# A change to a kernel

A Trainium2 kernel in raw Bass. Each change is traced through the code before it is run; then its result is given, and at the end why.

## The inputs

From the reference program:

~~~python
kernel_name = 'mk_decoder_preln_d1_seqx_r2_07b9dd'
~~~

The reference program's inputs, by name, type and shape:

~~~text
x: float32 [2, 2048, 512]
ctx_1024: float32 [2, 154, 512]
L0_attn_w_qkv: float32 [512, 1536]
L0_attn_proj_matrix: float32 [16, 32, 128]
L0_attn_w_out: float32 [512, 512]
L0_attn_b_out: float32 [512]
L0_xattn_Wq: float32 [512, 512]
L0_xattn_bq: float32 [512]
L0_xattn_Wk: float32 [512, 512]
L0_xattn_bk: float32 [512]
L0_xattn_Wv: float32 [512, 512]
L0_xattn_bv: float32 [512]
L0_xattn_Wo: float32 [512, 512]
L0_xattn_bo: float32 [512]
L0_ffn_router_w: float32 [512, 8]
L0_ffn_w_gate: float32 [8, 512, 256]
L0_ffn_w_up: float32 [8, 512, 256]
L0_ffn_w_down: float32 [8, 256, 512]
L0_ffn_ws_gate: float32 [512, 512]
L0_ffn_ws_up: float32 [512, 512]
L0_ffn_ws_down: float32 [512, 512]
~~~

## The kernel

This version passes the check below. Parts that the changes do not touch are left out, as marked.

~~~python
import itertools
from contextlib import ExitStack
import concourse.bass as bass
import numpy as np
from concourse import mybir
F32 = mybir.dt.float32
F32R = mybir.dt.float32r
BF16 = mybir.dt.bfloat16
ALU = mybir.AluOpType
ACT = mybir.ActivationFunctionType
AX = mybir.AxisListType
P = 128
HI, LO = 0, 1
PASSES = ((HI, HI), (HI, LO), (LO, HI))
D = 512
C = D // P
H = 16
HD = D // H
HG = P // HD
G = H // HG
F = 128
TB = 512
TT = TB // P
# ... lines 24 to 29 stand in the diff
UNITS = E + 2
FT = FE // P
UNIT = 2 * C * FE + FT * D
MULS = 7
X3_SLOTS = 3
QSLOTS = 8
# ... lines 36 to 41 left out
    first = UNIT + n % X3_SLOTS * X3_PART
# ... lines 43 to 46 left out
def constants():
    ident = np.eye(P, dtype=np.float32)
    quad = np.arange(P) // HD
    key = np.arange(P) % HD
    mask = (quad[:, None] == np.arange(HG)).astype(np.float32)
    mask_keys = mask * (key < KREM)[:, None]
    one_col = np.zeros((P, G, HD), np.float32)
# ... lines 54 to 70 left out
def decoder_kernel(nc, a, out):
    NB = a["x"].shape[0]
    BLK = a["x"].shape[1] // TB
    NBLK = NB * BLK
# ... lines 75 to 77 left out
    q_dram = nc.dram_tensor("q_scratch", [NBLK, 2, HD, H * TB], F32).ap()
# ... lines 79 to 82 left out
    with ExitStack() as whole:
        ident = whole.enter_context(nc.sbuf_tensor("ident", [P, P], F32))
        half = whole.enter_context(nc.sbuf_tensor("half", [P, TT], F32))
        stage = whole.enter_context(nc.sbuf_tensor("stage", [P, 3 * C * D], F32))
# ... lines 87 to 92 stand in the diff
            f_w = linear.enter_context(nc.sbuf_tensor("f_w", [3 * HD, H, F], F32R))
            qk3 = linear.enter_context(nc.sbuf_tensor("qk3", [3 * HD, H, TB], F32R))
            q_in = [linear.enter_context(nc.semaphore(f"li_q_in{g}")) for g in range(G)]
            with nc.sbuf_tensor("w_kv", [P, 2, 2, C, D], F32R) as w_kv:
                pass
            qp = linear.enter_context(nc.sbuf_tensor("qp", [P, QSLOTS, TB], F32))
            with nc.sbuf_tensor("qp_rest", [P, H - QSLOTS, TB], F32) as qp_rest:
                pass
            wq = linear.enter_context(nc.sbuf_tensor("wq", [P, 2, C, D], F32R))
            def first_heads(h):
# ... lines 103 to 121 stand in the diff
    def __init__(self):
        self.sems = {}
def a_rows(stage, f, row, half):
    at = (2 * row + half) * 2 * P
    return unit_slot(stage, f)[:, at:at + 2 * P]
def load_group(sp, q_dram, b, g, q3, landed):
    cols = slice(g * HG * TB, (g + 1) * HG * TB)
    for r, part in enumerate((HI, LO, HI)):
        sp.dma_start(q3[r * HD:(r + 1) * HD].bitcast(F32).rearrange("p h t -> p (h t)")[:, cols],
                     q_dram[b, part][:, cols]).then_inc(landed, 16)
def project(nc, a, NBLK, BLK, x_blk, q_dram, ident, f_w, k3, q_in, q_out, kv_w, ks_w, w_kv, first_heads, half,
            stage):
    NB = NBLK // BLK
# ... lines 135 to 182 left out
    JOBS = [(0, "T", t) for t in range(TT)]
# ... lines 184 to 186 left out
    POS = {key: n for n, key in enumerate(JOBS)}
    ACT_AT, DVE_AT, n_act, n_dve = {}, {}, 0, 0
# ... lines 189 to 192 left out
    with ExitStack() as ctx:
        def sb(name, shape, dt=F32):
            return ctx.enter_context(nc.sbuf_tensor("pr_" + name, shape, dt))
        def sem(name):
            return ctx.enter_context(nc.semaphore("pr_" + name))
# ... lines 198 to 213 left out
        w_in, x_in = [sem(f"w_in{n}") for n in range(3)], sem("x_in")
        k3_in = [sem(f"k3_in{n}") for n in range(PARTS)]
        f_in, next_in, const_in, const_set = sem("f_in"), sem("next_in"), sem("const_in"), sem("const_set")
        zero_set = sem("zero_set")
        w_hi, w_lo, f_hi, f_lo = sem("w_hi"), sem("w_lo"), sem("f_hi"), sem("f_lo")
        filled, act_read, dve_read = sem("filled"), sem("act_read"), sem("dve_read")
# ... lines 220 to 223 left out
        def bank_of(key):
            return pj[POS[key] % BANKS]
# ... lines 226 to 235 left out
        with nc.Block() as block:
            @block.sync
            def _(sp):
                def load_x(m):
                    if m:
                        sp.wait_ge(filled, POS[(m - 1, "T", TT - 1)] + 1)
                    sp.dma_start(x[:], x_blk[m]).then_inc(x_in, 16)
                def queries_out(m, part):
                    sp.wait_ge(dve_read, DVE_AT[(m, "Q", 2 * part + 1)])
                    groups = slice(2 * part, 2 * part + 2)
                    for s in (HI, LO):
                        for j in range(HG):
                            sp.dma_start(q_dram[m, s].rearrange("d (g j t) -> d g j t", g=G, j=HG)[:, groups, j],
                                         kq[j * HD:(j + 1) * HD, s, groups].bitcast(F32)).then_inc(q_out[part], 16)
                def keys_out(m, part):
                    sp.wait_ge(dve_read, DVE_AT[(m, "K", 2 * part + 1)])
# ... lines 252 to 254 left out
                    for r, s in enumerate((HI, LO, HI)):
                        for j in range(HG):
                            sp.dma_start(k3[r * HD:(r + 1) * HD].rearrange("p (g j) t -> p g j t", j=HG)[:, groups, j]
                                         .bitcast(F32),
                                         kq[j * HD:(j + 1) * HD, s, groups].bitcast(F32)).then_inc(k3_in[part], 16)
                load_x(0)
                sp.dma_start(ident[:], a["ident"]).then_inc(const_in, 16)
# ... lines 262 to 264 left out
                sp.dma_start(kp[0:3 * HD, 0:G].rearrange("p a f -> p (a f)"), a["features3"]).then_inc(f_in, 16)
# ... lines 266 to 508 left out
            def _(pe):
                def bank_free(key):
# ... lines 511 to 513 left out
                    elif n >= 0:
                        pe.wait_ge(dve_read, DVE_AT[JOBS[n]])
                def piece(key, lo, hi):
# ... lines 517 to 542 left out
                    if hi == length(key):
                        mm.then_inc(filled, 1)
                def ready(key):
# ... lines 546 to 550 left out
                    elif kind != "KS":
                        if kind == ("Q" if m < LAST else "K") and key[2] == 0:
                            pe.wait_ge(dve_read, DVE_AT[(m, "T", TT - 1)])
                        if m == 0 and key[2] == 0:
                            pe.wait_ge(w_lo, "QKV".index(kind) + 1)
# ... lines 556 to 591 left out
                pe.wait_ge(const_in, 16)
# ... lines 593 to 615 left out
                            head(HG * (g - 1) + t)
                for t in range(TT):
                    head(HG * (G - 1) + t)
# ... lines 619 to 625 stand in the diff
        0: [("ND", 3), ("XQ", 0, 0, 12)],
        1: [("XQ", 1, 0, 12)],
        2: [("R", 0), ("R", 1), ("R", 2), ("R", 3), ("XQ", 2, 0, 12)],
# ... lines 629 to 637 left out
    JOBS = []
# ... lines 639 to 644 left out
    POS = {key: n for n, key in enumerate(JOBS)}
    with ExitStack() as ctx:
        def sb(name, shape, dt=F32):
            return ctx.enter_context(nc.sbuf_tensor("li_" + name, shape, dt))
        def sem(name):
            return ctx.enter_context(nc.semaphore("li_" + name))
# ... lines 651 to 671 left out
        const_in, next_in, spread_set = sem("const_in"), sem("next_in"), sem("spread_set")
        wo_hi, wo_lo, wq_hi, wq_lo = sem("wo_hi"), sem("wo_lo"), sem("wq_hi"), sem("wq_lo")
        x_in, x1_out = sem("x_in"), sem("x1_out")
        h_full, bent_set, exp_set, qp_set = sem("h_full"), sem("bent_set"), sem("exp_set"), sem("qp_set")
# ... lines 676 to 687 left out
        def bank_of(i, kind, n):
            return bank[POS[(i, kind, n)] % BANKS]
        def slot_free(engine, n):
            engine.wait_ge(num_full, n // HG + 1 if n < QSLOTS else (n + H - QSLOTS) // HG + 1)
# ... lines 692 to 695 left out
        with nc.Block() as block:
            @block.sync
            def _(sp):
                def load_q(b, g):
                    sp.wait_ge(h_full, H * (b - 2) + HG * (g + 1))
# ... lines 701 to 708 left out
                sp.dma_start(spread_raw.rearrange("p g n -> p (g n)"), a["spread"]).then_inc(const_in, 16)
                sp.dma_start(bq[:], a["bqT"]).then_inc(const_in, 16)
                sp.dma_start(bias[:], a["b_out"].broadcast_to([P, D])).then_inc(const_in, 16)
                sp.dma_start(x[:], x_blk[0]).then_inc(x_in, 16)
                def slot(i, s, ahead, now, behind):
# ... lines 714 to 718 left out
                        sp.wait_ge(o_taken, TT * (i + 1))
                        sp.dma_start(x1_dram[i], x[:].rearrange("p t d -> p (t d)")).then_inc(x1_out, 16)
                    if now and s == 7 and i + 1 < NBLK:
# ... lines 722 to 727 stand in the diff
                        for n, name in enumerate(("WkT", "WvT", "WoT")):
                            sp.dma_start(staged(stage, n), a[name].rearrange("(c p) n -> p c n", p=P)).then_inc(next_in, 16)
                turns(slot)
                sp.wait_ge(next_in, 48)
                sp.wait_ge(x1_out, 16 * NBLK)
            @block.gpsimd
            def _(pool):
                nc.gpsimd.memset(tiny[:], 1e-8).then_inc(tiny_set, 1)
                pool.wait_ge(tiny_set, 1)
                pool.wait_ge(const_in, 48)
                def add_bias(i, t):
                    if t == 0:
                        pool.wait_ge(x_in, 16 * (i + 1))
                    nc.gpsimd.tensor_tensor(x[:, t], x[:, t], bias[:], ALU.add).then_inc(xb_set, 1)
                def reciprocal_low(i, n):
                    cols = slice(n * TB // 2, (n + 1) * TB // 2)
                    pool.wait_ge(rec_hi, 2 * i + n + 1)
                    nc.gpsimd.tensor_tensor(rec[:, LO, cols], den[:, 1, cols], rec[:, HI, cols].bitcast(F32),
# ... lines 746 to 764 left out
            def _(act):
# ... lines 766 to 796 left out
                def query(m, g):
                    if m == 0 and g == 0:
                        act.wait_ge(const_in, 48)
# ... lines 800 to 804 left out
                def slot(i, s, ahead, now, behind):
                    if i == -1 and s == 0:
                        nc.scalar.copy(wo[:, HI], staged(stage, 1)).then_inc(wo_hi, 1)
                    for h in range(PER * s, PER * (s + 1) if ahead else 0):
# ... lines 809 to 814 left out
                        act.wait_ge(h_full, n + 1)
# ... lines 816 to 820 left out
                    if i == 0 and s == 3:
                        act.wait_ge(num_full, G)
                        nc.scalar.copy(wq[:, HI], staged(stage, 2)).then_inc(wq_hi, 1)
# ... lines 824 to 948 left out
            def _(pe):
# ... lines 950 to 954 left out
                def head(b, h):
# ... lines 956 to 960 left out
                    nc.tensor.matmul(h_bank[n % HBANKS][:], f_w[:, h], q3[:, h], start=True, stop=True).then_inc(h_full, 1)
                def attend_group(b, g):
                    n = G * b + g
                    if b:
                        pe.wait_ge(qp_set, H * (b - 1) + HG * (g + 1))
# ... lines 966 to 1035 left out
def attend_cross(nc, a, NB, BLK, x1_dram, xq_dram, x2_dram, x3_dram, xq_out, x2_out, x3_out, ident, half, stage, first):
    SU = HG + 1
    SLOTS = 2 * SU
    NBLK = NB * BLK
    QRING = 6
    K3 = 3 * HD
    ROWS = K3 + 1
    KW = P + KPAD
    PIECES = [[(t, j) for j in range(3)] for t in range(TT)] + [[(t, 3) for t in range(3)], [(3, 3)]]
    MU = len(PIECES)
    mx = lambda i, g: [(i, "MX", g, u) for u in range(MU)]
# ... lines 1047 to 1049 left out
        one = lambda kind, *ns: [(i - 1, kind, n) for n in ns] if i else []
# ... lines 1051 to 1061 left out
    JOBS = [key for i in range(NBLK) for key in turn_jobs(i, 2, 5)] + LAST_JOBS
    VECTOR_JOBS = [key for i in range(NBLK) for key in turn_jobs(i, 3, MU) if key[1] not in ("T", "MT")] + LAST_JOBS[:-TT]
    POS = {key: n for n, key in enumerate(JOBS)}
    BANKS, SBANKS = 3, 2
    ON_ACT = [n for n, key in enumerate(JOBS) if key[1] in ("T", "MT")]
    DVE_AT = {key: n + 1 for n, key in enumerate(VECTOR_JOBS)}
    ACT_AT = {JOBS[n]: at + 1 for at, n in enumerate(ON_ACT)}
    with ExitStack() as ctx:
        def sb(name, shape, dt=F32):
            return ctx.enter_context(nc.sbuf_tensor("cr_" + name, shape, dt))
        def sem(name):
            return ctx.enter_context(nc.semaphore("cr_" + name))
        wo = sb("wo", [P, 2, C, D], F32R)
        k_w = sb("k_w", [ROWS, NB, H, KW], F32R)
        v_w = sb("v_w", [P, NB, D])
        v_rem = sb("v_rem", [P, NB, G, HG, HD])
        one_col = sb("one_col", [P, G, HD])
# ... lines 1079 to 1081 left out
        q3 = sb("q3", [ROWS, QRING, HG, TB], F32R)
# ... lines 1083 to 1086 left out
        x = sb("x", [P, TT, D])
        x3 = sb("x3", [P, C, TB])
        den = sb("den", [P, 2, TB])
# ... lines 1090 to 1096 stand in the diff
        small = sb("small", [P, 2 * HG])
        stats = sb("stats", [P, TT, 6])
        mv = sb("mv", [P, TT, 2])
        rstd = sb("rstd", [P, TT])
        pause = sb("pause", [P, 1])
        bank = [ctx.enter_context(nc.psum_tensor(f"cr_bank{n}", [P, 512], F32)) for n in range(BANKS)]
        s_bank = [ctx.enter_context(nc.psum_tensor(f"cr_s_bank{n}", [P, 512], F32)) for n in range(SBANKS)]
# ... lines 1104 to 1110 stand in the diff
        q_in = [sem(f"q_in{n}") for n in range(QRING)]
        filled, dve_read, act_read, s_full, s_read = (sem("filled"), sem("dve_read"), sem("act_read"), sem("s_full"),
                                                      sem("s_read"))
# ... lines 1114 to 1119 left out
        wk, wv, wo_raw = [staged(stage, n) for n in range(3)]
        K_COLS = 2 * G * KW
        rough = (num[:].rearrange("p g t -> p (g t)"), stage[:, 2 * C * D:3 * C * D])
        k_nat = [t[:, 0:K_COLS].bitcast(F32R).rearrange("p (s g k) -> p s g k", s=2, g=G) for t in rough]
# ... lines 1124 to 1129 stand in the diff
            return (G * i + g) % QRING
        def first_sources():
            return [a_rows(stage, 0, 0, 0), a_rows(stage, 0, 0, 1)] + [first.sums[:, k] for k in range(4)] + \
                [a_rows(stage, 0, 1, 1)]
        with nc.Block() as block:
            @block.sync
            def _(sp):
                def load_context(b):
                    sp.dma_start(ctx_t[:], a["ctxT"][b].rearrange("(c p) n -> p c n", p=P)).then_inc(ctx_in, 16)
                def load_q(i, g):
# ... lines 1140 to 1142 left out
                    if i == NBLK - 1 and g == 0:
                        for landed in xq_out:
                            sp.wait_ge(landed, 32 * NBLK)
# ... lines 1146 to 1159 stand in the diff
                    sp.wait_ge(act_read, ACT_AT[(i, "T", TT - 1)])
                    sp.dma_start(x3_dram[i], x3[:].rearrange("p g t -> p (g t)")).then_inc(x3_out, 16)
                def load_x(i):
                    if i:
# ... lines 1164 to 1176 stand in the diff
                    sp.dma_start(dst.rearrange("p g n -> p (g n)"), a[src]).then_inc(late_in, 16)
                sp.dma_start(bias[:], a["bo"].broadcast_to([P, D])).then_inc(late_in, 16)
                load_q(1, 0)
                load_q(1, 1)
                load_x(0)
                for i in range(NBLK):
                    for n in (4 * i + 6, 4 * i + 7, 4 * i + 8, 4 * i + 9):
                        if n < G * NBLK:
                            load_q(n // G, n % G)
# ... lines 1186 to 1192 stand in the diff
                        for part in range(FT):
                            sp.dma_start(unit_slot(stage, part).rearrange("p (c n) -> p c n", n=P),
                                         unit_part(a["units"], 0, part)).then_inc(next_in, 16)
                        sp.dma_start(unit_slot(stage, FT), unit_part(a["units"], 0, FT)).then_inc(next_in, 16)
                        sp.wait_ge(v_set, 2 * NB)
                        sp.wait_ge(x3_out, 16 * 2)
                        for n in range(X3_SLOTS):
                            sp.dma_start(x3_slot(stage, n), x3_part(x3_dram, n)).then_inc(next_in, 16)
# ... lines 1201 to 1204 left out
                sp.dma_start(first.x_last[:], x3_part(x3_dram, X3_SLOTS)).then_inc(first.sems["x_in"], 16)
                sp.dma_start(first.r_raw[:], a["router"].rearrange("(c p) n -> p c n", p=P))\
                    .then_inc(first.sems["const_in"], 16)
                stores(NBLK - 1)
            @block.gpsimd
# ... lines 1210 to 1219 stand in the diff
                    cols = slice(n * TB // 2, (n + 1) * TB // 2)
                    pool.wait_ge(rec_hi, 2 * i + n + 1)
                    nc.gpsimd.tensor_tensor(rec[:, LO, cols], den[:, 1, cols], rec[:, HI, cols].bitcast(F32),
                                            ALU.subtract).then_inc(rec_set, 1)
                def add_bias(i, t):
                    if t == 0:
                        pool.wait_ge(x_in, 16 * (i + 1))
                    nc.gpsimd.tensor_tensor(x[:, t], x[:, t], bias[:], ALU.add).then_inc(xb_set, 1)
                def normalised_low(i):
                    for g in range(G):
                        pool.wait_ge(norm_hi, G * i + g + 1)
                        nc.gpsimd.tensor_tensor(u[:, LO, g], num[:, g], u[:, HI, g].bitcast(F32), ALU.subtract)\
# ... lines 1232 to 1235 left out
                def first_sums():
                    a11, a12, a21, a22 = [a_rows(stage, 0, row, part) for row in range(2) for part in range(2)]
                    s1, s2, s4, s3 = [first.sums[:, k] for k in range(4)]
                    sum_set = first.sems["sum_set"]
                    pool.wait_ge(next_in, 16 * (1 + FT + X3_SLOTS))
                    pool.wait_ge(s_full, SU * G * NBLK)
                    nc.gpsimd.tensor_tensor(s1, a21, a22, ALU.add).then_inc(sum_set, 1)
                    pool.wait_ge(sum_set, 1)
                    nc.gpsimd.tensor_tensor(s2, s1, a11, ALU.subtract).then_inc(sum_set, 1)
                    pool.wait_ge(sum_set, 2)
                    nc.gpsimd.tensor_tensor(s4, a12, s2, ALU.subtract).then_inc(sum_set, 1)
                    nc.gpsimd.tensor_tensor(s3, a11, a21, ALU.subtract).then_inc(sum_set, 1)
                def first_low(js):
                    sources = first_sources()
                    for j in js:
                        pool.wait_ge(first.sems["w_hi"], j + 1)
                        nc.gpsimd.tensor_tensor(first.wg[:, 0, j, LO], sources[j], first.wg[:, 0, j, HI].bitcast(F32),
                                                ALU.subtract).then_inc(first.sems["w_lo"], 1)
# ... lines 1254 to 1281 left out
            def _(act):
                def context(b, groups=range(G)):
                    for g in groups:
                        act.wait_ge(filled, POS[(b, "CK", g)] + 1)
                        nc.scalar.activation(k_nat[b][:, HI, g], bank_of(b, "CK", g)[:, 0:KW], ACT.Identity,
                                             bias=bk[:, g:g + 1]).then_inc(k_hi, 1)
                def weights(i, g, lo=0, hi=SU):
# ... lines 1289 to 1294 left out
                    for j in range(lo, hi):
                        act.wait_ge(s_full, SU * n + j + 1)
                        nc.scalar.activation(ring[:, SU * (n % 2) + j], s_bank[(SU * n + j) % SBANKS][:], ACT.Exp,
                                             scale=float(HD) ** -0.5).then_inc(s_read, 1)
# ... lines 1299 to 1307 left out
                def normalised(i, groups=range(G)):
                    for g in groups:
                        act.wait_ge(dve_read, DVE_AT[(i, "R", g)])
                        nc.scalar.copy(u[:, HI, g], num[:, g]).then_inc(norm_hi, 1)
                def turned(i, tiles=range(TT)):
                    for t in tiles:
# ... lines 1314 to 1318 left out
                        act.wait_ge(filled, POS[(i, "T", t)] + 1)
                        nc.scalar.copy(x3[:, :, t * P:(t + 1) * P],
                                       bank_of(i, "T", t)[:].rearrange("p (c n) -> p c n", c=C)).then_inc(act_read, 1)
                def maxima_out(i):
                    act.wait_ge(filled, POS[(i, "MT")] + 1)
                    if i:
                        act.wait_ge(mx_in, 16 * G * i)
                    nc.scalar.copy(mxt[:], bank_of(i, "MT")[0:H, :]).then_inc(act_read, 1)
                    act.wait_ge(act_read, ACT_AT[(i, "MT")])
                    for g in range(G):
                        act.dma_start(q3[K3:ROWS, slot_of(i, g)].bitcast(F32).rearrange("p j t -> p (j t)"),
                                      mxt[g * HG:(g + 1) * HG].bitcast(F32)).then_inc(mx_in, 16)
                act.wait_ge(const_in, 48)
# ... lines 1332 to 1337 stand in the diff
                        weights(0, 1)
                        take_num(0, 0)
# ... lines 1340 to 1357 left out
                    if FETCH(i):
                        act.wait_ge(w_lo, 1)
# ... lines 1360 to 1370 left out
                act.wait_ge(next_in, 16 * (1 + FT + X3_SLOTS))
                for j, source in enumerate(first_sources()):
                    if j == 2:
                        act.wait_ge(first.sems["sum_set"], 4)
                    nc.scalar.copy(first.wg[:, 0, j, HI], source).then_inc(first.sems["w_hi"], 1)
                turned(NBLK - 1)
            @block.vector
            def _(dve):
                def context_keys(b, groups=range(G)):
                    for g in groups:
                        dve.wait_ge(k_hi, G * b + g + 1)
                        nc.vector.scalar_tensor_tensor(k_nat[b][:, LO, g], bank_of(b, "CK", g)[:, 0:KW], bk[:, g:g + 1],
                                                       k_nat[b][:, HI, g].bitcast(F32), ALU.add, ALU.subtract)\
                            .then_inc(dve_read, 1)
                def context_values(b):
                    dve.wait_ge(filled, POS[(b, "CV", 0)] + 1)
                    nc.vector.tensor_tensor(v_w[:, b], bank_of(b, "CV", 0)[:], bv[:], ALU.add).then_inc(dve_read, 1)
                    dve.wait_ge(filled, POS[(b, "CV", 1)] + 1)
                    nc.vector.tensor_tensor(v_tmp[b], bank_of(b, "CV", 1)[:], bv[:], ALU.add).then_inc(dve_read, 1)
                    dve.wait_ge(dve_read, DVE_AT[(b, "CV", 1)])
# ... lines 1391 to 1396 left out
                def maximum(i, g, n):
                    if g == 0 and n == 0:
                        if i:
                            dve.wait_ge(filled, POS[(i - 1, "MT")] + 1)
                        else:
                            dve.wait_ge(zero_set, 1)
                    dve.wait_ge(filled, POS[(i, "MX", g, n)] + 1)
# ... lines 1404 to 1407 left out
                    nc.vector.tensor_reduce(dst.rearrange("p t j -> p (t j)") if t == t_end else dst[:, :, 0], src, AX.X,
                                            ALU.max).then_inc(dve_read, 1)
                def maxima(units):
                    for i, _, g, n in units:
                        maximum(i, g, n)
# ... lines 1413 to 1422 left out
                def normalise(i):
                    for g in range(G):
                        dve.wait_ge(num_taken, G * i + g + 1)
                        dve.wait_ge(filled, POS[(i, "R", g)] + 1)
                        nc.vector.tensor_tensor(num[:, g], num[:, g], bank_of(i, "R", g)[:], ALU.mult)\
                            .then_inc(dve_read, 1)
                def add_out(i, t):
                    dve.wait_ge(xb_set, TT * i + t + 1)
                    dve.wait_ge(filled, POS[(i, "O", t)] + 1)
                    nc.vector.tensor_tensor(x[:, t], x[:, t], bank_of(i, "O", t)[:], ALU.add).then_inc(dve_read, 1)
                def moments(i, t):
                    n = TT * i + t
                    dve.wait_ge(dve_read, DVE_AT[(i, "O", t)])
# ... lines 1436 to 1441 left out
                def norm(i, t):
                    dve.wait_ge(rstd_set, TT * i + t + 1)
                    if t >= 2:
                        dve.wait_ge(filled, POS[(i, "T", t - 2)] + 1)
                    nc.vector.tensor_scalar(xn[:, t % 2], x[:, t], mv[:, t, 0:1], rstd[:, t:t + 1],
                                            ALU.subtract, ALU.mult).then_inc(xn_set, 1)
                dve.wait_ge(const_in, 48)
                for i in range(NBLK):
                    m, m3 = ahead(i, 2), ahead(i, 3)
# ... lines 1451 to 1460 stand in the diff
                    divide(i - 1)
                    maxima(ahead(i, 0))
                    normalise(i - 1)
                    maxima(ahead(i, 1))
                    maxima(m[0:3])
                    add_out(i - 1, 0)
                    maxima(m[3:5])
                    moments(i - 1, 0)
                    maxima(m[5:6])
                    add_out(i - 1, 1)
                    maxima(m3[0:2])
                    moments(i - 1, 1)
                    maxima(m3[2:4])
                    norm(i - 1, 0)
                    maxima(m3[4:6])
# ... lines 1476 to 1490 left out
                dve.wait_ge(next_in, 16 * (1 + FT + X3_SLOTS))
                nc.vector.tensor_tensor(first.t_a[:], b12, b11, ALU.subtract).then_inc(first.sems["t_set"], 1)
                dve.wait_ge(first.sems["t_set"], 1)
                dve.wait_ge(first.sems["x_in"], 16)
                nc.vector.tensor_tensor(first.t_b[:], first.x_last[:], first.t_a[:], ALU.subtract)\
                    .then_inc(first.sems["t_set"], 1)
# ... lines 1497 to 1506 left out
            def _(pe):
                def bank_free(*key):
                    n = POS[key] - BANKS
                    if n >= 0 and n in ON_ACT:
                        pe.wait_ge(act_read, ACT_AT[JOBS[n]])
                    elif n >= 0:
                        pe.wait_ge(dve_read, DVE_AT[JOBS[n]])
                def context_keys(b, g):
                    if g == 0:
                        pe.wait_ge(ctx_in, 16 * (b + 1))
# ... lines 1517 to 1528 stand in the diff
                    bank_free(i, "MX", g, n)
                    if n == 0:
                        q = G * i + g
                        pe.wait_ge(q_in[q % QRING], 48 * (q // QRING + 1))
                    if g == 0 and n == 0 and i % BLK == 0:
                        pe.wait_ge(k_in, 16 * K_DMAS * (i // BLK + 1))
                    for at, (t, j) in enumerate(PIECES[n]):
                        mm = nc.tensor.matmul(bank_of(i, "MX", g, n)[:, at * KEYS:(at + 1) * KEYS],
                                              q3[0:K3, slot_of(i, g), j, t * P:(t + 1) * P],
                                              k_w[0:K3, i // BLK, g * HG + j, 0:KEYS],
                                              start=True, stop=True, skip_group_check=True)
                    mm.then_inc(filled, 1)
                def maxima(units):
                    for i, _, g, n in units:
                        maximum(i, g, n)
                def turn_maxima(i):
                    bank_free(i, "MT")
                    pe.wait_ge(dve_read, DVE_AT[(i, "MX", G - 1, MU - 1)])
                    for t in range(TT):
                        mm = nc.tensor.transpose(bank_of(i, "MT")[:, t * P:(t + 1) * P], mxp[:, t], ident[:])
                    mm.then_inc(filled, 1)
# ... lines 1550 to 1557 stand in the diff
                    out = s_bank[(n + j) % SBANKS][:]
                    if j < HG:
                        mm = nc.tensor.matmul(out, k_w[:, i // BLK, g * HG + j, 0:P], q3[:, slot_of(i, g), j], start=True,
                                              stop=True)
                    else:
                        for h in range(HG):
                            mm = nc.tensor.matmul(out[h * HD:(h + 1) * HD], k_w[:, i // BLK, g * HG + h, P:KW].bitcast(F32),
# ... lines 1565 to 1567 left out
                def scores(i, g, units):
                    score(i, g, 0)
                    score(i, g, 1)
                    maxima(units[0:2])
                    score(i, g, 2)
                    score(i, g, 3)
                    maxima(units[2:4])
                    score(i, g, 4)
                    maxima(units[4:6])
# ... lines 1577 to 1611 left out
                def spread_out(i):
                    def part(g, n):
                        cols = slice(n * TB // 2, (n + 1) * TB // 2)
                        for s in (HI, LO):
                            mm = nc.tensor.matmul(bank_of(i, "R", g)[:, cols], spread[:, g], rec[:, s, cols],
                                                  start=(s == HI), stop=(s == LO), skip_group_check=True)
# ... lines 1618 to 1623 left out
                    for g in range(BANKS):
                        part(g, 1).then_inc(filled, 1)
                    for g in range(BANKS, G):
                        bank_free(i, "R", g)
                        part(g, 0)
                        part(g, 1).then_inc(filled, 1)
                def out_proj(i, t, lo, hi):
                    if lo == 0:
# ... lines 1632 to 1637 stand in the diff
                                              start=(n == 0), stop=(n == 3 * G - 1))
                    if hi == 3 * G:
                        mm.then_inc(filled, 1)
                def transposes(i, t):
# ... lines 1642 to 1646 left out
                    mm.then_inc(filled, 1)
                def out_tile(i, t, units):
                    out_proj(i, t, 0, 6)
                    maxima(units)
                    out_proj(i, t, 6, 3 * G)
                for i in range(NBLK):
                    m, b = ahead(i, 2), i // BLK + 1
                    if i == 0:
# ... lines 1655 to 1657 left out
                            context_values(0, n)
                        for g in range(G):
                            maxima(mx(0, g))
# ... lines 1661 to 1667 stand in the diff
                        score(i, 0, 1)
                        dens_heads(i - 1, G - 1)
                        score(i, 0, 2)
# ... lines 1671 to 1682 left out
                    if i:
                        out_tile(i - 1, 0, m[0:2])
                        maxima(m[2:3])
                        out_tile(i - 1, 1, m[3:5])
                        maxima(m[5:6])
                    else:
                        maxima(m)
# ... lines 1690 to 1718 left out
def experts(nc, a, NB, BLK, x2_dram, x3_dram, w_dram, x2_out, x3_out, out_bat, ident,
# ... lines 1720 to 1729 left out
    JOBS = [("LG", 0, 0), ("LG", 0, 1)]
# ... lines 1731 to 1737 left out
    POS = {key: n for n, key in enumerate(JOBS)}
    def done(n, f, j):
        return 2 * MULS * n + MULS * f + j + 1
    with ExitStack() as ctx:
        def sb(name, shape, dt=F32):
            return ctx.enter_context(nc.sbuf_tensor("ex_" + name, shape, dt))
        def sem(name):
            return ctx.enter_context(nc.semaphore("ex_" + name))
# ... lines 1746 to 1748 left out
        wg, sums, r_raw, x_last, t_a, t_b = first.wg, first.sums, first.r_raw, first.x_last, first.t_a, first.t_b
# ... lines 1750 to 1772 left out
        x_in, const_in, sum_set, w_hi, w_lo, t_set = [first.sems[name] for name in ("x_in", "const_in", "sum_set", "w_hi",
# ... lines 1774 to 1796 left out
        def bank_of(*key):
            return pd[POS[key] % 2]
        with nc.Block() as block:
            @block.sync
            def _(sp):
# ... lines 1802 to 1804 left out
                def keep_weights(n, f):
                    sp.wait_ge(w_lo, done(n, f, MULS - 1))
                    sp.wait_ge(w_out, 16 * (FT * n + f))
                    sp.dma_start(w_dram[n, f], wg[:, f].bitcast(F32)).then_inc(w_out, 16)
                def fetch_weights(n, f, p):
# ... lines 1810 to 1812 left out
                    sp.dma_start(wg[:, f, lo:hi].bitcast(F32), w_dram[e, f][:, lo:hi]).then_inc(w_back[f], 16)
                def load_tokens(half):
                    sp.wait_ge(x_lo, MULS * half)
                    for n in range(X3_SLOTS):
                        sp.dma_start(x3_slot(stage, n), x3_part(x3_dram, 4 * half + n)).then_inc(x_in, 16)
# ... lines 1818 to 2102 left out
                    nc.vector.scalar_tensor_tensor(acc[:, at], bank_of("D", n, i)[:], share[:, NT * half + at, e:e + 1],
                                                   acc[:, at], ALU.mult, ALU.add).then_inc(d_taken, 1)
# ... lines 2105 to 2252 left out
                            mm = nc.tensor.matmul(bank_of("D", n, i)[:], ht[:, s, f, k, t * P:(t + 1) * P],
                                                  wd[:, n % 2, m, f * D:(f + 1) * D], start=(at == 0),
                                                  stop=(at == 3 * FT - 1))
# ... lines 2256 to 2273 left out
def kernel(**inputs):
# ... lines 2275 to 2282 left out
    ctx = f["ctx_1024"].transpose(0, 2, 1)
    rest = np.concatenate([ctx[:, :, P:], np.repeat(ctx[:, :, -1:], KPAD - KREM, 2)], 2)
    ctx_t = np.concatenate([ctx[:, :, :P], rest, rest, rest, rest, rest], 2)
# ... lines 2286 to 2311 left out
~~~

## The check

Each version is built for the chip and then run in the instruction-level simulator with its race detector on. The run must end, and the outputs must be finite and agree with the reference within bounds. A version can fail by a data race, a semaphore race, a deadlock, NaN or inf, wrong values, a read of memory that it has not written, or a refusal by the build. The simulator fills memory that was never written with NaN and refuses most reads of bytes that still belong to an earlier tile. The race detector takes semaphore waits and drains, with what follows from them, as order. Queue order serves between TensorE's matmuls and transposes, except in the row-tile case below; on another engine it does not order a compute instruction's write after an earlier compute instruction's read, whatever the distance. It also counts as data races, when nothing orders them, two engines on one PSUM bank and 32-partition quadrant, reads included; two matmuls from different row tiles of one tiling mode into one bank and quadrant; and two Pool instructions in which different Q7 cores both read or both write the same 16 partitions, the cores being counted from each operand's start partition. A wait on an engine's compute instruction covers its earlier compute instructions. Most reads of SBUF or PSUM bytes last written under another tensor's name are refused, padding included.

## Change 1, to the kernel above

~~~diff
--- before.py
+++ after.py
@@ -24,6 +24,7 @@
 KEYS = 154
 KREM = KEYS - P
 KPAD = 32
+CTXW = P + KPAD + P
 E = 8
 TOP = 6
 FE = 256
@@ -87,6 +88,20 @@
         q_out = [whole.enter_context(nc.semaphore(f"q_out{n}")) for n in range(2)]
         xq_out = [whole.enter_context(nc.semaphore(f"xq_out{n}")) for n in range(2)]
         x2_out, x3_out = whole.enter_context(nc.semaphore("x2_out")), whole.enter_context(nc.semaphore("x3_out"))
+        first = First()
+        with ExitStack() as places:
+            def place(name, shape, dt=F32):
+                return places.enter_context(nc.sbuf_tensor("first_" + name, shape, dt))
+            place("skipped", [P, 2 * FT * D * 2])
+            with nc.sbuf_tensor("first_keys", [P, H * (P + KPAD)], F32), nc.sbuf_tensor("first_ctx", [P, C, CTXW], F32) as ctx:
+                first.ctx = ctx
+            first.wg = place("wg", [P, FT, MULS, 2, 2 * P], F32R)
+            place("skipped2", [P, 4 * TB])
+            first.sums = place("sums", [P, 4, 2 * P])
+            first.r_raw = place("r_raw", [P, C, P])
+            first.x_last, first.t_a, first.t_b = [place(name, [P, 2 * TB]) for name in ("x_last", "t_a", "t_b")]
+        for name in ("ctx_in", "x_in", "const_in", "sum_set", "w_hi", "w_lo", "t_set"):
+            first.sems[name] = whole.enter_context(nc.semaphore("first_" + name))
         with ExitStack() as linear:
             kv_w = linear.enter_context(nc.sbuf_tensor("kv_w", [P, NB, H, HD], F32))
             ks_w = linear.enter_context(nc.sbuf_tensor("ks_w", [P, NB, H, HD], F32))
@@ -103,19 +118,7 @@
                 return qp[:, h] if h < QSLOTS else qp_rest[:, h - QSLOTS]
             project(nc, a, NBLK, BLK, x_blk, q_dram, ident, f_w, qk3, q_in, q_out, kv_w, ks_w, w_kv, first_heads, half, stage)
             attend_linear(nc, a, NBLK, BLK, x_blk, q_dram, x1_dram, xq_dram, ident, f_w, qk3, q_in, q_out, xq_out, kv_w, ks_w, qp,
-                          first_heads, wq, half, stage)
-        first = First()
-        with ExitStack() as places:
-            def place(name, shape, dt=F32):
-                return places.enter_context(nc.sbuf_tensor("first_" + name, shape, dt))
-            place("skipped", [P, 2 * FT * D * 2])
-            first.wg = place("wg", [P, FT, MULS, 2, 2 * P], F32R)
-            place("skipped2", [P, 4 * TB])
-            first.sums = place("sums", [P, 4, 2 * P])
-            first.r_raw = place("r_raw", [P, C, P])
-            first.x_last, first.t_a, first.t_b = [place(name, [P, 2 * TB]) for name in ("x_last", "t_a", "t_b")]
-        for name in ("x_in", "const_in", "sum_set", "w_hi", "w_lo", "t_set"):
-            first.sems[name] = whole.enter_context(nc.semaphore("first_" + name))
+                          first_heads, wq, half, stage, first)
         attend_cross(nc, a, NB, BLK, x1_dram, xq_dram, x2_dram, x3_dram, xq_out, x2_out, x3_out, ident, half, stage, first)
         experts(nc, a, NB, BLK, x2_dram, x3_dram, w_dram, x2_out, x3_out, out_bat, ident, stage, first)
 class First:
@@ -619,7 +622,7 @@
                     piece((1, "KS"), HG * t, HG * (t + 1))
                 piece((1, "KV"), 0, length((1, "KV")))
 def attend_linear(nc, a, NBLK, BLK, x_blk, q_dram, x1_dram, xq_dram, ident, f_w, q3, q_in, q_out, xq_out, kv_w, ks_w, qp,
-                  first_heads, wq, half, stage):
+                  first_heads, wq, half, stage, first):
     SLOTS, PER, HBANKS, BANKS = 8, 2, 3, 3
     MM = C * len(PASSES)
     PLAN = {
@@ -722,6 +725,10 @@
                         sp.wait_ge(x1_out, 16 * (i + 1))
                         sp.wait_ge(xn_set, TT * (i + 1))
                         sp.dma_start(x[:], x_blk[i + 1]).then_inc(x_in, 16)
+                    if i == NBLK - 1 and s == 0:
+                        sp.wait_ge(h_full, H * (NBLK - 1))
+                        sp.dma_start(first.ctx[:], a["ctxT"][0].rearrange("(c p) n -> p c n", p=P))\
+                            .then_inc(first.sems["ctx_in"], 16)
                     if i == 0 and s == 7:
                         sp.wait_ge(wo_lo, 1)
                         sp.wait_ge(wq_lo, 1)
@@ -1090,7 +1097,6 @@
         rec = sb("rec", [P, 2, TB], F32R)
         mxp = sb("mxp", [P, TT, P])
         mxt = sb("mxt", [H, TB], F32R)
-        CTXW = P + KPAD + P
         ctx_t = sb("ctx_t", [P, C, CTXW])
         bv = sb("bv", [P, D])
         bk = sb("bk", [P, C])
@@ -1104,7 +1110,7 @@
         p_num = [ctx.enter_context(nc.psum_tensor(f"cr_p_num{n}", [P, 512], F32)) for n in range(2)]
         p_den = ctx.enter_context(nc.psum_tensor("cr_p_den", [P, 512], F32))
         w_hi, w_lo, const_in, late_in, zero_set = sem("w_hi"), sem("w_lo"), sem("const_in"), sem("late_in"), sem("zero_set")
-        next_in, ctx_in = sem("next_in"), sem("ctx_in")
+        next_in, ctx_in = sem("next_in"), first.sems["ctx_in"]
         k_zero, k_row, spread_set = sem("k_zero"), sem("k_row"), sem("spread_set")
         k_hi, v_set, k_in = sem("k_hi"), sem("v_set"), sem("k_in")
         x_in = sem("x_in")
@@ -1124,6 +1130,12 @@
         v_tmp = [t[:, K_COLS:K_COLS + D] for t in rough]
         spread_raw = xn[:, 0].rearrange("p (g n) -> p g n", g=G)
         K_DMAS = 3 * HG
+        def key_rows(b, r, j):
+            return k_w[r * HD:(r + 1) * HD, b].rearrange("p (g j) k -> p g j k", j=HG)[:, :, j, 0:KEYS].bitcast(F32)
+        def key_source(b, s, j):
+            return k_nat[b][j * HD:(j + 1) * HD, s, :, 0:KEYS].bitcast(F32)
+        def context_of(b):
+            return ctx_t if b else first.ctx
         def bank_of(*key):
             return bank[POS[key] % BANKS]
         def slot_of(i, g):
@@ -1146,14 +1158,12 @@
                     src = xq_dram[i].rearrange("s (j d) (g t) -> s d g j t", j=HG, g=G)
                     for r, s in enumerate((HI, LO, HI)):
                         sp.dma_start(q3[r * HD:(r + 1) * HD, n % QRING].bitcast(F32), src[s, :, g]).then_inc(q_in[n % QRING], 16)
-                def place_keys(b):
+                def place_keys(b, js):
                     sp.wait_ge(dve_read, DVE_AT[(b, "CK", G - 1)])
-                    if b == 0:
-                        sp.wait_ge(k_zero, NB)
+                    sp.wait_ge(k_zero, b + 1)
                     for r, s in enumerate((HI, HI, LO)):
-                        for j in range(HG):
-                            sp.dma_start(k_w[r * HD:(r + 1) * HD, b].rearrange("p (g j) k -> p g j k", j=HG)[:, :, j, 0:KEYS]
-                                         .bitcast(F32), k_nat[b][j * HD:(j + 1) * HD, s, :, 0:KEYS].bitcast(F32)).then_inc(k_in, 16)
+                        for j in js:
+                            sp.dma_start(key_rows(b, r, j), key_source(b, s, j)).then_inc(k_in, 16)
                 def stores(i):
                     sp.wait_ge(dve_read, DVE_AT[(i, "O", TT - 1)])
                     sp.dma_start(x2_dram[i], x[:].rearrange("p t d -> p (t d)")).then_inc(x2_out, 16)
@@ -1164,13 +1174,12 @@
                         sp.wait_ge(x2_out, 16 * i)
                         sp.wait_ge(xn_set, TT * i)
                     sp.dma_start(x[:].rearrange("p t d -> p (t d)"), x1_dram[i]).then_inc(x_in, 16)
-                load_context(0)
                 sp.dma_start(bk[:], a["bkT"]).then_inc(const_in, 16)
                 sp.dma_start(small[:], a["small"]).then_inc(const_in, 16)
                 sp.dma_start(bv[:], a["bv"].broadcast_to([P, D])).then_inc(const_in, 16)
                 load_q(0, 0)
                 load_q(0, 1)
-                place_keys(0)
+                place_keys(0, range(HG // 2))
                 load_q(0, 2)
                 load_q(0, 3)
                 for dst, src in ((one_col[:], "one_col"), (rem_ones[:], "rem_ones"), (spread_raw, "spread")):
@@ -1186,7 +1195,7 @@
                     if i % BLK == 0 and i + BLK < NBLK:
                         load_context(i // BLK + 1)
                     if FETCH(i):
-                        place_keys(i // BLK + 1)
+                        place_keys(i // BLK + 1, range(HG))
                     if i == NBLK - 2:
                         sp.wait_ge(dve_read, DVE_AT[(NB - 1, "CV", 1)])
                         sp.wait_ge(k_in, 16 * K_DMAS * NB)
@@ -1210,10 +1219,12 @@
             def _(pool):
                 nc.gpsimd.memset(mxp[:], 0.0).then_inc(zero_set, 1)
                 for b in range(NB):
+                    if b:
+                        pool.wait_ge(filled, POS[(0, "CV", 1)] + 1)
                     nc.gpsimd.memset(k_w[:, b].bitcast(F32), 0.0).then_inc(k_zero, 1)
-                pool.wait_ge(k_zero, NB)
-                nc.gpsimd.memset(k_w[K3:ROWS, :, :, 0:KEYS].bitcast(F32), -1.0).then_inc(k_row, 1)
-                pool.wait_ge(k_row, 1)
+                    pool.wait_ge(k_zero, b + 1)
+                    nc.gpsimd.memset(k_w[K3:ROWS, b, :, 0:KEYS].bitcast(F32), -1.0).then_inc(k_row, 1)
+                pool.wait_ge(k_row, NB)
                 pool.wait_ge(late_in, 64)
                 nc.gpsimd.tensor_copy(spread[:], spread_raw).then_inc(spread_set, 1)
                 def reciprocal_low(i, n):
@@ -1332,6 +1343,11 @@
                 for i in range(NBLK):
                     if i == 0:
                         context(0)
+                        act.wait_ge(dve_read, DVE_AT[(0, "CK", G - 1)])
+                        act.wait_ge(k_zero, 1)
+                        for r, s in enumerate((HI, HI, LO)):
+                            for j in range(HG // 2, HG):
+                                act.dma_start(key_rows(0, r, j), key_source(0, s, j)).then_inc(k_in, 16)
                         nc.scalar.copy(wo[:, HI], wo_raw).then_inc(w_hi, 1)
                         maxima_out(0)
                         weights(0, 0)
@@ -1451,10 +1467,10 @@
                     if i == 0:
                         context_keys(0)
                         context_values(0)
+                        for g in range(G):
+                            maxima(mx(0, g))
                         dve.wait_ge(w_hi, 1)
                         nc.vector.tensor_tensor(wo[:, LO], wo_raw, wo[:, HI].bitcast(F32), ALU.subtract).then_inc(w_lo, 1)
-                        for g in range(G):
-                            maxima(mx(0, g))
                         for g in range(G):
                             maxima(ahead(0, g))
                         continue
@@ -1517,12 +1533,12 @@
                     bank_free(b, "CK", g)
                     for c in range(C):
                         mm = nc.tensor.matmul(bank_of(b, "CK", g)[:, 0:KW], wk[:, c, g * P:(g + 1) * P],
-                                              ctx_t[:, c, 0:KW], start=(c == 0), stop=(c == C - 1))
+                                              context_of(b)[:, c, 0:KW], start=(c == 0), stop=(c == C - 1))
                     mm.then_inc(filled, 1)
                 def context_values(b, n):
                     bank_free(b, "CV", n)
                     for c in range(C):
-                        mm = nc.tensor.matmul(bank_of(b, "CV", n)[:], ctx_t[:, c, n * KW:n * KW + P], wv[:, c],
+                        mm = nc.tensor.matmul(bank_of(b, "CV", n)[:], context_of(b)[:, c, n * KW:n * KW + P], wv[:, c],
                                               start=(c == 0), stop=(c == C - 1))
                     mm.then_inc(filled, 1)
                 def maximum(i, g, n):
@@ -1550,8 +1566,8 @@
                 def score(i, g, j):
                     n = SU * (G * i + g)
                     if g == 0 and j == 0:
-                        if i == 0:
-                            pe.wait_ge(k_row, 1)
+                        if i % BLK == 0:
+                            pe.wait_ge(k_row, i // BLK + 1)
                         pe.wait_ge(mx_in, 16 * G * (i + 1))
                     if n + j >= SBANKS:
                         pe.wait_ge(s_read, n + j - SBANKS + 1)
@@ -1632,6 +1648,8 @@
                         bank_free(i, "O", t)
                     for n in range(lo, hi):
                         g, (s, m) = n // 3, PASSES[n % 3]
+                        if i == 0 and t == 0 and n == 0:
+                            pe.wait_ge(w_lo, 1)
                         if t == 0 and n % 3 == 0:
                             pe.wait_ge(norm_lo, G * i + g + 1)
                         mm = nc.tensor.matmul(bank_of(i, "O", t)[:], u[:, s, g, t * P:(t + 1) * P], wo[:, m, g],
@@ -1661,7 +1679,6 @@
                         turn_maxima(0)
                         pe.wait_ge(late_in, 64)
                         pe.wait_ge(spread_set, 1)
-                        pe.wait_ge(w_lo, 1)
                         scores(0, 0, [])
                     else:
                         score(i, 0, 0)
~~~

### Trace

1. The hunks, in order.
- `CTXW` = 128+32+128 = 288 moves to module level.
- The `first` tensors are placed before `linear`. New: `first_keys`, `first_ctx` [128, 4, 288] and semaphore `first_ctx_in`.
- `attend_linear` receives `first`; SP loads `ctxT[0]` into `first.ctx` at `i == NBLK - 1`, `s == 0`, after a wait on `h_full`.
- `attend_cross` takes `ctx_in` from `first.sems`; helpers `key_rows`, `key_source`, `context_of` are added.
- `place_keys(b, js)` waits `k_zero >= b + 1`; `load_context(0)` goes; SP places `j` = 0, 1 for batch 0 and all four for later batches.
- Pool: zero memset and −1 row memset now alternate per batch on `k_w`; batch 1 waits on `filled`.
- ACT issues the key DMAs for `j` = 2, 3 on `k_in`.
- DVE: `wo[:, LO]` moves behind `maxima(mx(0, g))`.
- PE: reads `context_of(b)`, waits `k_row` per batch, and the `w_lo` wait moves into `out_proj`.

2. Where does `first.ctx` lie? Offsets are in bytes past `stage`. `skipped` is 2·2·512·2·4 = 16384. `first_keys` is 16·160·4 = 10240, so `first_ctx` covers 26624 to 31232 (4·288·4 = 4608). Both are freed before `wg` is placed, so `wg` stays at 16384. `rough` has two entries, which gives NB = 2. In `linear`, `kv_w` 4096 + `ks_w` 4096 + `f_w` 8192 put `qk3` at 16384, 2048 bytes per head. `first.ctx` therefore overlays heads 5, 6 and part of 7. In `attend_cross`, `wo` takes 0 to 16384, `k_w[:, 0]` 16384 to 26624 and `k_w[:, 1]` 26624 to 36864. The overlay there is batch 1 of `k_w` only. Peak space does not grow.

3. Does the early load overwrite queries still to be read? `load_q(b, g)` waits `h_full >= H * (b - 2) + HG * (g + 1)`, the heads of block b−1. So head h of block b raises `h_full` to 16(b−1)+h+1: block 1 gives 1 to 16, the last block ends at 16(NBLK−1). The new wait `H * (NBLK - 1)` is exactly that last value, so every printed matmul on `q3[:, h]` is complete. ACT takes heads under `ahead`, one turn early, so the count is reached without SP's last turn. Other uses of `q3` in the left-out lines cannot be seen. The source is 128 + 5·32 = 288 wide, equal to `CTXW`.

4. `ctx_in`. The early DMA gives 16; `context_keys(0, 0)` waits 16. Could `load_context(1)` fill that wait? SP issues it after `place_keys(0, ...)`, whose wait `dve_read >= DVE_AT[(0, "CK", 3)]` follows PE's matmuls and hence PE's wait. Batch 1 waits 32 and reads `ctx_t`, written only by `load_context(1)`. All 128 partitions of `first.ctx` are written under that name, and PE's wait on 16 precedes the first read.

5. Does the zero memset of `k_w[:, 1]` destroy the context early? It follows `pool.wait_ge(filled, POS[(0, "CV", 1)] + 1)`. PE runs the CK jobs and both CV jobs before `maxima(mx(0, g))`, and the Trainium skill's page "TensorE: Matmul & The Clock Gate" states that matmuls complete in program order. CV 1 is the last reader of `first.ctx`. The memset covers all 97 partitions of batch 1, so later reads find bytes written as `k_w`. No cycle arises: the CK and CV jobs wait on `ctx_in` and `dve_read`, and DVE's CK steps wait on `const_in` and `k_hi`, none of them on Pool.

6. Pool's neighbours, run by hand.
- P1: memset `mxp[:]`, start partition 0.
- P2: memset `k_w[:, 0]`, partitions 0–96, `k_zero` = 1. Same cores per partition as P1.
- `pool.wait_ge(k_zero, 1)`.
- P3: memset `k_w[K3:ROWS, 0, ...]`, start partition 96, `k_row` = 1. Counted from its start, core 0 writes the group 96–111.
- `pool.wait_ge(filled, POS[(0, "CV", 1)] + 1)`.
- P4: memset `k_w[:, 1]`, start partition 0; core 6 writes partition 96.
- `pool.wait_ge(k_zero, 2)`, P5 (row of batch 1), `pool.wait_ge(k_row, 2)`, then the `spread` copy.

P2→P3, P4→P5 and P5→copy each have a wait on the earlier instruction. Is P3 ordered before P4? The only wait between them is on `filled`. That count would have to follow `k_row >= 1`. PE first waits on `k_row` in `score(0, 0, 0)`, after `turn_maxima(0)`, well past CV 1; its first `k_in` wait is in `maximum`, also later, and `k_in` follows only `k_zero`. The chain behind CV 1 (step 5) holds no Pool semaphore. The Trainium skill's page "GPSIMD Engine Reference" warns that consecutive Pool instructions are no barrier between the Q7 cores. The check counts two unordered Pool instructions in which different cores write the same 16 partitions as a data race, and words the rule by partitions, not bytes. The old code had a single row memset fenced by `k_zero >= NB` before and `k_row >= 1` after; the fence after it is now outside the loop. P3 and P4 are cores 0 and 6 writing group 96–111 with nothing ordering them.

7. `k_in`. SP issues 3·2 = 6 DMAs, ACT 3·2 = 6; together 12 = `K_DMAS`, 192 = `16 * K_DMAS`. PE waits only for the full 192, then 384. Both issuers wait for `dve_read` at (0, CK, 3) and `k_zero >= 1`. They write rows 0–95 at disjoint `j`; P3 writes row 96. ACT's `dve_read` wait needs `k_hi` up to 4, which `context(0)` raises just before. ACT issues plain DMAs already in `maxima_out`. Batch 1 waits `k_zero >= 2`, after P4.

8. `k_row` on PE: i = 0 waits 1, i = BLK waits 2, other blocks none. P5 follows the `k_zero >= 2` wait, which covers P3, so the value 1 can only come from P3.

9. `w_lo`. `out_proj(0, 0, 0, 6)` is PE's first reader of `wo`, and at n = 0 it waits `w_lo >= 1`, which follows `w_hi`. DVE now waits `w_hi` after the maxima of block 0; ACT raises it before `maxima_out(0)`, needing only the step 7 waits, so no cycle forms. `wo_raw` shares bytes with `k_nat[1]` and `v_tmp[1]`; `act.wait_ge(w_lo, 1)` under `FETCH(i)` guards that reuse, and DVE's batch-1 writes follow `k_hi`. The lines right after that wait are left out. The `dve_read` increments keep their order, since the moved instruction raises only `w_lo`.

10. Weighing. The overlay of `first.ctx` is closed on both sides (steps 3, 5), the counts agree, and no wait cycle appears. The one open pair is P3 against P4, missing its order on every schedule and met at the start of `attend_cross`. Values would not suffer, as the bytes differ; the doubt is only whether the detector applies its rule to disjoint bytes. By the rule as worded, the run is expected to stop with a data race between the two Pool memsets.

Verdict before the run: it fails with a data race (chance of passing: 14 in 100).

### Result

The version failed with a data race.

~~~text
RaceCondition: Serialization hazard (Pool instruction with Q7 core 0 writing SBUF partitions 96-111 then Pool instruction with Q7 core 6 writing SBUF partitions 96-111): the earlier instruction is Pool instruction #261 and engine Pool is only synchronized with Pool instructions through #260 when the current instruction issues; two Q7 cores both reading, or both writing, the same 16 SBUF partitions at the same time can corrupt data and hang the Pool engine (seen on trn2 hardware). Make the Pool engine wait for the earlier instruction's completion before it issues the current one.
Earlier instruction:
I-10012 :  PL Memset wait:S[cr_k_zero]>=1 out=[dt.float32@cr_k_w_set+491520:[[5120, 1], [160, 16], [1, 154]]] mode=Const constant=3212836864  update:S[cr_k_row]++1
Current instruction:
I-10014 :  PL Memset wait:S[cr_filled]>=6 out=[dt.float32@cr_k_w_set+2560:[[5120, 97], [1, 2560]]] mode=Const constant=0  update:S[cr_k_zero]++1
~~~

## Trying a fix

Step 6 found this fault. Instruction I-10012, with core 0 on partitions 96-111 and `cr_k_row` update, is its P3; I-10014, with core 6 and wait `cr_filled` >= 6, is its P4. The repair must supply P3's completion before P4, which a wait on `k_row` gives.

~~~diff
--- before.py
+++ after.py
@@ -1221,4 +1221,5 @@
                 for b in range(NB):
                     if b:
+                        pool.wait_ge(k_row, b)
                         pool.wait_ge(filled, POS[(0, "CV", 1)] + 1)
                     nc.gpsimd.memset(k_w[:, b].bitcast(F32), 0.0).then_inc(k_zero, 1)
~~~

Before batch 1's zero memset, `k_row` must reach 1, and only batch 0's row memset can raise it, so the reported pair is ordered. That memset needs only `k_zero` at 1, so no cycle forms, and no count or space changes. The other Pool pairs printed here are fenced or use the same cores. What remains is a later fault that the early stop hid, perhaps around the shared context bytes or in left-out lines. Chance of passing: 86 in 100.

The patched version passed the check.

The run confirms that the wait on `k_row` removes the reported pair, and it raises no later fault; the patched version was not run on a chip. The patch cures the fault: the wait makes Pool hold the second zero memset until the first row memset has completed. It gives up only that overlap between the two memsets and keeps the whole change. A wait on `k_row >= b + 1` right after the row memset would serve as well.

## Why change 1 failed

The rule that decides comes from the check and the message: two Pool instructions in which different Q7 cores write the same 16 partitions need between them a wait that covers the earlier one's completion, or an explicit drain, even on disjoint bytes. Before the change, the single row memset stood between `pool.wait_ge(k_zero, NB)` and `pool.wait_ge(k_row, 1)`, so no zero memset could run beside it.

The message reports corruption and hangs on trn2. A chip is likely exposed if the two memsets overlap (not run).

The trace in hindsight. Step 6 decided it. The result settles the doubt in step 10: the detector applies its rule to disjoint bytes. Step 10's "Values would not suffer" is unproven, as the message speaks of corrupted data. Step 3 inferred the `h_full` numbering and ACT's early turn from partly left-out lines; steps 4, 5 and 9 rested on left-out job order and waits. The patched version keeps all those lines and passes, so the simulator raises nothing there.

To carry over. When Pool instructions are regrouped into a loop, check every pair, across trips too, in which different Q7 cores, counted from each operand's start partition, both read or both write the same 16 partitions. Pool must have the earlier one's completion before it issues the later, by a wait on the earlier one or on something that follows its completion, or by an explicit drain, even where the bytes differ.
